# A change to a kernel

A Trainium2 kernel in raw Bass. Each change is traced through the code before it is run; then its result is given, and at the end why.

## The inputs

From the reference program:

~~~python
kernel_name = 'mk_decoder_preln_d1_seqx_r4_1e4f9d'
~~~

The reference program's inputs, by name, type and shape:

~~~text
x: float32 [2, 512, 1024]
ctx_4096: float32 [2, 1024, 1024]
L0_attn_q_codes: int32 [1024, 4096]
L0_attn_q_scales: float32 [8, 4096]
L0_attn_k_codes: int32 [1024, 1024]
L0_attn_k_scales: float32 [8, 1024]
L0_attn_v_codes: int32 [1024, 1024]
L0_attn_v_scales: float32 [8, 1024]
L0_attn_o_codes: int32 [4096, 1024]
L0_attn_o_scales: float32 [32, 1024]
L0_xattn_x1_scale: float32 [1]
L0_xattn_x1_zp: float32 [1]
L0_xattn_x2_scale: float32 [1]
L0_xattn_x2_zp: float32 [1]
L0_ffn_weight: float32 [1024, 1024]
~~~

## The kernel

This version passes the check below. Parts that the changes do not touch are left out, as marked.

~~~python
from contextlib import ExitStack
import numpy as np
import concourse.bass as bass
from concourse import mybir
ALU = mybir.AluOpType
ACT = mybir.ActivationFunctionType
AX_X = mybir.AxisListType.X
F32 = mybir.dt.float32
F16 = mybir.dt.float16
BF16 = mybir.dt.bfloat16
I32 = mybir.dt.int32
P = 128
B, S, D = 2, 512, 1024
NH, NKV, HD, GS = 32, 8, 128, 128
RF = NH // NKV
TT = B * S // P
TB = S // P
KB = D // P
CTX = 1024
NB = D // S
EPS = 1e-5
LN_AT_ONCE = 4
CODE_ZERO = 8.0
SOFT_SCALE = float(HD) ** -0.5
MASKED = -1e30
QMAX = 255.0
Q_MID = 128.0
ROUND = 1.5 * 2.0 ** 23
H_UP = 2.0 ** 10
W_UP = 2.0 ** 12
# ... lines 31 to 33 left out
PIECE = 512
CHUNK = 8 * PIECE
KV_CHUNKS = 4
KV_TILES = 8 * KV_CHUNKS
ROPE_KV = KV_TILES // 2
FIRST_PIECES = 8 * (KV_CHUNKS + 1)
N_PIECES = 8 * (KV_CHUNKS + 2 * NKV)
SLOTS = B * RF
N_SLOTS = NKV * SLOTS
# ... lines 43 to 52 left out
def slot_pieces(i, first, last):
    out, at = [], 0
    for s in range(SLOTS):
        for what in SLOT_PIECES.get(s, []):
            if what[0] == "Q" and s >= RF and last:
                continue
            if s == i and not (what[0] == "Q" and s < RF and first):
                out.append((at, what))
            at += 1
    return out
def piece_at(what, last=False):
    return next(at for s in range(SLOTS) for at, w in slot_pieces(s, False, last) if w == what)
# ... lines 65 to 69 left out
         + [("piece", m) for m in range(2, 6)] + [("roots", TB), ("tile", 0)]
# ... lines 71 to 74 left out
SCORE_AT = {3: 0, 2: 512, 0: 896, 1: 1024}
SCORE_COL = {3: 0, 2: 1, 0: 2, 1: 3}
PROB_UNITS = [[(0, 0)], [(1, 0), (3, 384)], [(2, 0)]]
PROB_AT = {0: 0, 1: 512, 3: 896, 2: 1024}
# ... lines 79 to 85 stand in the diff
        def psum(name):
            return ctx.enter_context(nc.psum_tensor(name, [P, 2, 512], F32))
        def sem(name):
            return ctx.enter_context(nc.semaphore(name))
        x_acc = sb("x_acc", [P, TT, D], F32)
        hT = sb("hT", [P, 2, KB, TT * P], F16)
        k_sb = sb("k_sb", [P, NKV, 2, B * S], F16)
        v_sb = sb("v_sb", [P, NKV, 2, TT, HD], F16)
        w_a = sb("w_a", [P, 2, CHUNK], F16)
# ... lines 95 to 98 left out
        q_sb = sb("q_sb", [P, 2, S], F16)
        rot = sb("rot", [P, S], F32)
        swapped = sb("swapped", [P, S], F32)
        cos_t = sb("cos_t", [P, S], F32)
# ... lines 103 to 108 stand in the diff
        stats = sb("stats", [P, LN_AT_ONCE, NB, 6], F32)
        mean_var = sb("mean_var", [P, LN_AT_ONCE, 2], F32)
        root = sb("root", [P, 4, LN_AT_ONCE], F32)
        neg_max = sb("neg_max", [P, 4], F32)
        row_sum = sb("row_sum", [P, 4], F32)
        row_inv = sb("row_inv", [P, 4], F32)
        scal = sb("scal", [P, 10], F32)
        ones_b = sb("ones_b", [P, P], BF16)
        ctx_raw = sb("ctx_raw", [P, S], F32)
# ... lines 118 to 122 left out
                    v_sb[:, :, :, :, :].rearrange("p h l t d -> p h l (t d)").bitcast(BF16)]
        hT32 = words(hT[:, :, :, :], "p l k t -> p (l k t)", 8)
        wf_raw, wf_sign = [hT32[:, r, :] for r in (0, 1, 5)], [hT32[:, r, :] for r in (2, 6)]
# ... lines 126 to 131 stand in the diff
        h3 = [stage_c[:, :, :].bitcast(F32).rearrange("p r n -> p (r n)"),
              stage_s[:, :, :].rearrange("p r n -> p (r n)")]
        h3_T = w_b[:, :, :].rearrange("p l n -> p (l n)").rearrange("p (r l k t) -> p r l k t", r=4, l=2, k=KB)
        bw_place = [(k_sb[:, 4:7, :, :], 0), (i2_place[1].bitcast(F16)[:, 4:7, :, :], 3),
                    (wa32[:, 0:2, :].bitcast(F16).rearrange("p r (l n) -> p r l n", l=2), 6)]
        def bw_T(k0, k1, l):
            place, first = bw_place[k0 // 3]
# ... lines 139 to 142 left out
        proj_ps, score_ps, probT_ps, out_ps = psum("proj_ps"), psum("score_ps"), psum("probT_ps"), psum("out_ps")
# ... lines 144 to 146 left out
        stage_landed = [sem(f"stage_landed{r}") for r in range(2)]
        piece_scaled = sem("piece_scaled")
        piece_hi = sem("piece_hi")
        piece_done = sem("piece_done")
        own = sem("own")
        own_act = sem("own_act")
        var_ready = sem("var_ready")
        root_ready = sem("root_ready")
        norm_ready = sem("norm_ready")
# ... lines 156 to 161 stand in the diff
        sin_done = sem("sin_done")
        rope_summed = sem("rope_summed")
        rope_hi = sem("rope_hi")
# ... lines 165 to 168 left out
        exp_done = sem("exp_done")
        inv_ready = sem("inv_ready")
# ... lines 171 to 177 left out
        o_done = sem("o_done")
# ... lines 179 to 181 left out
        ctx_landed = sem("ctx_landed")
        ctx_scaled = sem("ctx_scaled")
        ctx_shifted = sem("ctx_shifted")
        ctx_ready = sem("ctx_ready")
# ... lines 186 to 213 left out
        ctx_rows = ctx_in.rearrange("b (k p) d -> (b k) p d", p=P)
        wf_rows = ffn_w.rearrange("(k p) d -> k p d", p=P)
        def piece_region(what):
            kind, a, b = what
# ... lines 218 to 223 stand in the diff
            body(0)
            with eng.Fori(1, CTX_GROUPS + 1) as g:
                body(g, True)
# ... lines 227 to 229 left out
        def ctx_half(g, i):
            q = (g - 1) * SLOTS + i
            dst = i2_place[i // 4][:, bass.ds(g - 1, 1), (i // 2) % 2, (i % 2) * S:(i % 2 + 1) * S]
# ... lines 233 to 235 left out
        def _(sp):
            def load_piece(n, r):
                sp.dma_start(stage_c[:, r, :], codes[bass.ds(n, 1), :, :].rearrange("a p n -> (a p) n"))\
                    .then_inc(stage_landed[r], 16)
                sp.dma_start(stage_s[:, r, :],
                             scales[bass.ds(n, 1), :].broadcast_to([P, PIECE])).then_inc(stage_landed[r], 16)
            for t in range(TB):
                sp.dma_start(x_acc[:, t, :], x_rows[t]).then_inc(x_landed[t], 16)
            load_piece(0, 0)
            load_piece(1, 1)
            for t in range(TB, TT):
                sp.dma_start(x_acc[:, t, :], x_rows[t]).then_inc(x_landed[t], 16)
            with sp.Fori(1, N_PIECES // 2) as m:
# ... lines 249 to 255 stand in the diff
                sp.dma_start(wf_raw[t % 3], wf_rows[t]).then_inc(wf_landed[t % 3], 16)
            for t in range(TT):
                sp.wait_ge(y_ready, 2 * t + 2)
                sp.dma_start(out_rows[t], x_acc[:, t, :]).then_inc(out_stored, 16)
            sp.wait_ge(out_stored, 16 * TT)
        @block.tensor
        def _(pe):
# ... lines 263 to 266 left out
            def proj_tile(n, r, w_at, stat_is_weight, tok, swait):
                w, col = w_at
                if not (isinstance(n, int) and n < 2):
                    pe.wait_ge(proj_swapped, n - 1)
                    pe.wait_ge(proj_read, n - 1)
                pe.wait_ge(*swait)
                for kb in range(KB):
                    if stat_is_weight:
                        stat = lambda l: w[:, l, col + kb * P:col + (kb + 1) * P]
                        mov = lambda l: hT[:, l, kb, tok:tok + S]
                    else:
                        stat = lambda l: hT[:, l, kb, tok:tok + P]
                        mov = lambda l: w[:, l, col + kb * PIECE:col + (kb + 1) * PIECE]
                    last = three_products(proj_ps[:, r, :], stat, mov, kb == 0, kb == KB - 1)
                last.then_inc(proj_done, 1)
            def turn_h(t):
# ... lines 283 to 285 left out
                for u in range(2):
                    for k in range(4):
                        mm = pe.transpose(h_banks[t % 3][:, u, k * P:(k + 1) * P],
                                          hn[:, t % 4, (4 * u + k) * P:(4 * u + k + 1) * P], ident[:, :])
                    mm.then_inc(h_turned, 1)
# ... lines 291 to 301 left out
            pe.wait_ge(h_ready, 2 * TB)
            for n in range(TB):
                kv_tile(n)
                if n == 2:
                    for t in range(TB, TT - 1):
                        turn_h(t)
            turn_h(TT - 1)
# ... lines 309 to 322 stand in the diff
                    pe.wait_ge(proj_ready, p + (ROPE_KV + 1))
                if not (isinstance(p, int) and 3 * p + u < 2):
                    pe.wait_ge(exp_done, p * 3 + (u - 1))
                for qb, off in SCORE_UNITS[u]:
# ... lines 327 to 334 left out
                    mm = pe.matmul(o, q[1], k[0], start=False, stop=True)
                mm.then_inc(s_done, 1)
            def turn(p, i, u):
# ... lines 338 to 342 left out
                for kb, off in PROB_UNITS[u]:
                    for qb in range(kb, TB):
                        mm = pe.transpose(probT_ps[:, r, off + (qb - kb) * P:off + (qb - kb + 1) * P],
                                          prob[:, SCORE_AT[qb] + kb * P:SCORE_AT[qb] + (kb + 1) * P], ident[:, :])
                mm.then_inc(t_done, 1)
            def weigh(p, i, g, r):
# ... lines 349 to 351 left out
                for kb, l, m in order + [(0, 1, 0)]:
                    w = (TB - kb) * P
                    mm = pe.matmul(out_ps[:, r, kb * P:S],
                                   v_sb[:, bass.ds(g, 1), l, b * TB + kb, :].rearrange("p a d -> p (a d)"),
# ... lines 356 to 376 stand in the diff
                small = isinstance(p, int)
                if use == 0 and not (small and p < 2):
                    pe.wait_ge(ao_ready, min(p - 1, N_SLOTS) if small else p - 1)
                if use == 1 and not (small and p <= O_LAG):
                    pe.wait_ge(o_added, p * 2 + (-2 * O_LAG))
                if use == 2:
                    pe.wait_ge(o_added, p * 2 + (1 - 2 * O_LAG))
            def slot(g, i, after_o=lambda k: None):
                p = g * SLOTS + i
                known = isinstance(p, int)
                prev = (g, i - 1) if i else (g - 1, SLOTS - 1)
                nxt = (g, i + 1) if i < SLOTS - 1 else (g + 1, 0)
                has_prev = not (known and (p == 0 or p > N_SLOTS))
# ... lines 390 to 424 stand in the diff
                            pe.wait_ge(cc_ready, h + 1)
                        for k in range(KB):
                            mm = pe.matmul(proj_ps[:, h, :], ones_b[:, :], i2_tile(b * KB + k)[:, h * S:(h + 1) * S],
                                           start=(k == 0), stop=(k == KB - 1))
                        mm.then_inc(col_summed, 1)
            def turn_weights(t):
                pe.wait_ge(wf_ready, t + 1)
                banks = (score_ps, proj_ps)[t % 2]
                if t == 1:
                    pe.wait_ge(cc_ready, B * NB)
                if t >= 2:
                    pe.wait_ge(wf_split, 2 * t - 2)
                for u in range(2):
                    for k in range(4):
                        mm = pe.transpose(banks[:, u, k * P:(k + 1) * P],
                                          wf_out[:, t % 2, (4 * u + k) * P:(4 * u + k + 1) * P], ident[:, :])
                    mm.then_inc(wf_turned, 1)
            def turn_i1(t):
# ... lines 443 to 446 left out
                for k in range(KB):
                    mm = pe.transpose(i1_ps[:, k * P:(k + 1) * P], i1[:, t % 2, k * P:(k + 1) * P], ident_b[:, :])
                mm.then_inc(i1_turned, 1)
            def cross(t):
                b = t // TB
                pe.wait_ge(i1T_ready, t + 1)
                if t == 0:
                    pe.wait_ge(wf_split, 2 * KB)
                for h in range(NB):
                    if t >= 1:
                        pe.wait_ge(x2_ready, 2 * t - 1 + h)
                    for k in range(KB):
                        mm = pe.matmul(score_ps[:, h, :], i1_T[:, t % 2, k, :],
                                       i2_tile(b * KB + k)[:, h * S:(h + 1) * S],
                                       start=(k == 0), stop=(k == KB - 1))
                    mm.then_inc(xat_done, 1)
            def turn_h3(t):
                pe.wait_ge(h3_ready, t + 1)
                for u in range(2):
                    if t == 0:
                        pe.wait_ge(o_added, 2 * N_SLOTS)
                    else:
                        pe.wait_ge(h3_split, 2 * t - 1 + u)
                    for k in range(4):
                        mm = pe.transpose(out_ps[:, u, k * P:(k + 1) * P],
                                          h3[t % 2][:, (4 * u + k) * P:(4 * u + k + 1) * P], ident[:, :])
                    mm.then_inc(h3_turned, 1)
            def dense(t):
                pe.wait_ge(h3_split, 2 * t + 2)
                for h in range(NB):
                    if t >= 1:
                        pe.wait_ge(y_ready, 2 * t - 1 + h)
                    for k in range(KB):
# ... lines 480 to 486 stand in the diff
            each_group(pe, body)
            for i in range(O_LAG):
                if i == O_LAG - 1:
# ... lines 490 to 500 left out
        def _(act):
            act.dma_start(ident[:, :], ident_in).then_inc(const_landed, 16)
            act.dma_start(swapped[:, 0:P], mask_in).then_inc(const_landed, 16)
            act.dma_start(cos_t[:, :], rope_cos).then_inc(const_landed, 16)
            act.dma_start(sin_t[:, :], rope_sin).then_inc(const_landed, 16)
            act.dma_start(scal[:, 0:4], q_scalars.broadcast_to([P, 4])).then_inc(scal_landed, 16)
# ... lines 507 to 511 left out
            def piece(n, r, region, free=None):
                w, col = region
                act.wait_ge(piece_scaled, n + 1)
                if free is not None:
# ... lines 516 to 527 stand in the diff
                    act.wait_ge(*free)
                act.activation(dst, rot[:, :], ACT.Copy).then_inc(rope_hi, 1)
            def h_part(t):
# ... lines 531 to 535 left out
            def kv_piece(m):
                c, j = divmod(m, 8)
                piece(m, m % 2, ((w_a, w_b)[c % 2], j * PIECE), (proj_done, 8 * (c - 1)) if c >= 2 else None)
            def kv_part(n):
# ... lines 540 to 546 stand in the diff
                    act.activation(v_sb[:, (c - 2) * RF:(c - 1) * RF, 0, j, :],
                                   proj_ps[:, n % 2, :].rearrange("p (h d) -> p h d", h=RF), ACT.Copy,
                                   scale=1.0 / (H_UP * W_UP)).then_inc(proj_swapped, 1)
            for what, n in START:
                if what == "roots":
                    next_roots(TB)
                else:
# ... lines 554 to 564 stand in the diff
                r = (3 * i + u) % 2
                act.wait_ge(t_done, p * 3 + (u + 1))
                if u == 0 and not (isinstance(p, int) and p == 0):
                    act.wait_ge(pv_done, p)
                act.activation(probT[:, 0, UNIT_AT[u]:UNIT_AT[u] + UNIT_W[u]], probT_ps[:, r, 0:UNIT_W[u]],
                               ACT.Copy, scale=P_UP).then_inc(probT_hi, 1)
            def exps(p, i, u):
# ... lines 572 to 575 left out
                for qb, off in SCORE_UNITS[u]:
                    w, c = (qb + 1) * P, SCORE_COL[qb]
                    ins = act.activation(prob[:, SCORE_AT[qb]:SCORE_AT[qb] + w], score_ps[:, r, off:off + w], ACT.Exp,
# ... lines 579 to 596 stand in the diff
                pi = (i - 1) % SLOTS
                first, last = first_and_last(g)
                has_prev = not (known and (p == 0 or p > N_SLOTS))
                has_scores = not (known and p >= N_SLOTS)
                has_next = not (known and p >= N_SLOTS - 1)
                if with_ctx:
                    q, _ = ctx_half(g, i)
# ... lines 604 to 628 stand in the diff
                    pb = pi // RF
                    act.wait_ge(pv_done, p)
                    if not (known and p - 1 < SLOTS):
# ... lines 632 to 641 stand in the diff
                    slot(g, i, with_ctx)
            def weight_sums(t):
                act.wait_ge(wf_landed[t % 3], 16 * (t // 3 + 1))
# ... lines 645 to 669 left out
            def i1_T_part(t):
                act.wait_ge(i1_turned, t + 1)
                act.activation(i1_T[:, t % 2, :, :].rearrange("p k t -> p (k t)"),
                               probT_ps[:, 0, :].bitcast(BF16), ACT.Copy).then_inc(i1T_ready, 1)
# ... lines 674 to 704 left out
        def _(pool):
            def sine(n_rope, n):
                pool.wait_ge(proj_swapped, n + 1)
                pool.tensor_tensor(swapped[:, :], swapped[:, :], sin_t[:, :], ALU.mult).then_inc(sin_done, 1)
            def norm(qb):
                at, w, col = SCORE_AT[qb], (qb + 1) * P, SCORE_COL[qb]
                return pool.tensor_tensor(prob[:, at:at + w], prob[:, at:at + w],
                                          row_inv[:, col:col + 1].broadcast_to([P, w]), ALU.mult)
# ... lines 713 to 722 stand in the diff
                    if not (isinstance(p, int) and p >= N_SLOTS - 1):
                        sine(p + 17, p + (KV_TILES + 1))
                    pool.wait_ge(inv_ready, p * 2 + 2)
                    norm(1).then_inc(norm_done, 1)
            each_group(pool, body)
            for t in range(KB + 1):
# ... lines 729 to 732 left out
                if t >= 1:
                    pool.wait_ge(wf_diff, t)
                    pool.tensor_tensor(wf_out[:, (t - 1) % 2, :], wf_out[:, (t - 1) % 2, :], wf_raw[(t - 1) % 3],
                                       ALU.add).then_inc(wf_ready, 1)
        @block.vector
        def _(dve):
# ... lines 739 to 748 left out
            def row_roots(k, last):
# ... lines 750 to 753 left out
                dve.tensor_scalar(root[:, 0, 0:k], mean_var[:, 0:k, 1], EPS, None, ALU.add).then_inc(var_ready, 1)
# ... lines 755 to 758 left out
                then_own(dve.tensor_tensor(root[:, 3, 0:k], root[:, 3, 0:k], root[:, 2, 0:k], ALU.mult))
                then_own(dve.tensor_scalar(root[:, 3, 0:k], root[:, 3, 0:k], -0.5, 1.5, ALU.mult, ALU.add))
                then_own(dve.tensor_tensor(root[:, 3, 0:k], root[:, 3, 0:k], root[:, 2, 0:k], ALU.mult))
# ... lines 762 to 767 stand in the diff
                                         ALU.add, ALU.mult).then_inc(piece_scaled, 1)
            def piece_lo(n, r, region):
                w, col = region
# ... lines 771 to 781 stand in the diff
                dve.tensor_tensor(rot[:, :], rot[:, :], swapped[:, :], ALU.add).then_inc(rope_summed, 1)
# ... lines 783 to 788 stand in the diff
                for m in ms:
                    piece_lo(m, m % 2, ((w_a, w_b)[m // 8 % 2], m % 8 * PIECE))
            def kv_part(n):
# ... lines 792 to 798 stand in the diff
                    dve.wait_ge(proj_swapped, n + 1)
                    dve.scalar_tensor_tensor(
                        v_sb[:, (c - 2) * RF:(c - 1) * RF, 1, j, :],
                        proj_ps[:, n % 2, :].rearrange("p (h d) -> p h d", h=RF), 1.0 / (H_UP * W_UP),
                        v_sb[:, (c - 2) * RF:(c - 1) * RF, 0, j, :], ALU.mult, ALU.subtract)\
                        .then_inc(proj_read, 1)
            def h_stats(first):
                for c in range(TB):
                    dve.wait_ge(x_landed[first + c], 16)
                    ins = row_stats(c, first + c)
                row_roots(TB, ins)
            def h_norm(t):
                if t >= TB:
                    dve.wait_ge(h_turned, 2 * (t - TB) + 2)
                normalise(hn[:, t % TB, :], t, t % TB).then_inc(norm_ready, 1)
            def h_split(t):
                for u in range(2):
                    dve.wait_ge(h_hi, 2 * t + u + 1)
                    dve.scalar_tensor_tensor(hT[:, 1, 4 * u:4 * u + 4, t * P:(t + 1) * P],
                                             h_banks[t % 3][:, u, :].rearrange("p (k t) -> p k t", k=4), H_UP,
                                             hT[:, 0, 4 * u:4 * u + 4, t * P:(t + 1) * P],
                                             ALU.mult, ALU.subtract).then_inc(h_ready, 1)
# ... lines 821 to 835 left out
            dve.tensor_scalar(scal[:, 7:8], scal[:, 3:4], -1.0, Q_MID, ALU.mult, ALU.add)
            dve.tensor_scalar(scal[:, 8:9], scal[:, 3:4], -float(CTX), Q_MID * CTX, ALU.mult, ALU.add)
            dve.tensor_tensor(scal[:, 9:10], scal[:, 0:1], scal[:, 2:3], ALU.mult)
# ... lines 839 to 849 stand in the diff
                rope_lo(p + 16, q_sb[:, 0, :], q_sb[:, 1, :])
            def probT_lo(p, i, u):
                at, w = UNIT_AT[u], UNIT_W[u]
                dve.wait_ge(probT_hi, p * 3 + (u + 1))
                dve.scalar_tensor_tensor(probT[:, 1, at:at + w], probT_ps[:, (3 * i + u) % 2, 0:w], P_UP,
                                         probT[:, 0, at:at + w], ALU.mult, ALU.subtract).then_inc(probT_ready, 1)
            def maxima(p, i, units):
                cols = []
                for u in units:
                    dve.wait_ge(s_done, p * 3 + (u + 1))
                    for qb, off in SCORE_UNITS[u]:
                        c = SCORE_COL[qb]
                        cols.append(c)
                        ins = dve.tensor_reduce(neg_max[:, c:c + 1], score_ps[:, (3 * i + u) % 2, off:off + (qb + 1) * P],
                                                AX_X, ALU.max)
                ins.then_inc(max_raw, 1)
                dve.wait_ge(max_raw, p * 2 + (1 if 0 in units else 2))
                lo, hi = min(cols), max(cols) + 1
                dve.tensor_scalar(neg_max[:, lo:hi], neg_max[:, lo:hi], -SOFT_SCALE, None, ALU.mult)\
                    .then_inc(max_ready, 1)
            def o_add(p, i, k):
                t = (2 * (i - O_LAG) + k) % 16
                tb, nh = TB * (t // 8) + t % 4, (t // 4) % 2
                dve.wait_ge(o_done, p * 2 + (k + 1 - 2 * O_LAG))
                xs = x_acc[:, tb, nh * S:(nh + 1) * S]
                dve.scalar_tensor_tensor(xs, out_ps[:, (3 * i + 2 * k) % 2, :], 1.0 / (O_UP * W_UP), xs,
                                         ALU.mult, ALU.add).then_inc(o_added, 1)
            def slot(g, i, after_o=lambda k: None, with_ctx=False):
                p = g * SLOTS + i
                known = isinstance(p, int)
                pi = (i - 1) % SLOTS
                first, last = first_and_last(g)
                has_prev = not (known and (p == 0 or p > N_SLOTS))
# ... lines 883 to 943 stand in the diff
                for i in range(SLOTS):
                    slot(g, i, with_ctx=with_ctx)
            def weight_diff(t):
                col = t % 2
# ... lines 948 to 952 left out
                dve.scalar_tensor_tensor(wf_out[:, col, :], wf_sign[col], sums[:, 2 + col:3 + col], wf_raw[t % 3],
                                         ALU.mult, ALU.subtract).then_inc(wf_diff, 1)
# ... lines 955 to 965 left out
            def column_part():
                for b in range(B):
                    for h in range(NB):
                        dve.wait_ge(col_summed, b * NB + h + 1)
                        dve.tensor_scalar(cc[:, b, h * S:(h + 1) * S], proj_ps[:, h, :], scal[:, 8:9], scal[:, 6:7],
                                          ALU.add, ALU.mult).then_inc(cc_ready, 1)
# ... lines 972 to 1019 left out
            for t in range(TT):
# ... lines 1021 to 1023 left out
                last = row_stats(0, t)
                if more:
                    last = row_stats(1, t + 2)
# ... lines 1027 to 1039 left out
def _pairs_apart(w):
    r, n = w.shape
    return w.reshape(r, n // HD, HD // 2, 2).transpose(0, 1, 3, 2).reshape(r, n)
def _stream(q, k, v, o, rows):
    q, k = _pairs_apart(q), _pairs_apart(k)
    def heads(w, h, half):
        t = w[:, h * HD:(h + 1) * HD].reshape(KB, rows, HD)[half * 4:half * 4 + 4]
        return t.transpose(1, 0, 2).reshape(rows, PIECE)
    pieces = []
# ... lines 1049 to 1070 left out
def kernel(**inputs):
# ... lines 1072 to 1076 left out
    cos, sin = _rope_tables()
    rows, cols = np.arange(P)[:, None], np.arange(P)[None, :]
    arrays = {
        "x": a["x"],
# ... lines 1081 to 1086 stand in the diff
        "rope_cos": cos,
        "rope_sin": sin,
        "ident": (rows == cols).astype(np.float32),
        "mask": np.where(cols > rows, np.float32(MASKED), np.float32(0.0)),
# ... lines 1091 to 1099 left out
~~~

## The check

Each version is built for the chip and then run in the instruction-level simulator with its race detector on. The run must end, and the outputs must be finite and agree with the reference within bounds. A version can fail by a data race, a semaphore race, a deadlock, NaN or inf, wrong values, a read of memory that it has not written, or a refusal by the build. The simulator fills memory that was never written with NaN and refuses most reads of bytes that still belong to an earlier tile.

## Change 1, to the kernel above

~~~diff
--- before.py
+++ after.py
@@ -79,7 +79,9 @@
 PROB_W = 1280
 UNIT_AT = [0, 512, 1024]
 UNIT_W = [512, 512, 256]
-def build(nc, x_in, ctx_in, codes, scales, q_scalars, ffn_w, rope_cos, rope_sin, ident_in, mask_in, out):
+BY_ACT = (0, 2, 4)
+BY_DVE = (1, 3, 5, 6, 7)
+def build(nc, x_in, ctx_in, codes, scales, q_scales, q_scalars, ffn_w, rope_cos, rope_sin, ident_in, mask_in, out):
     with ExitStack() as ctx:
         def sb(name, shape, dt):
             return ctx.enter_context(nc.sbuf_tensor(name, shape, dt))
@@ -103,6 +105,7 @@
         sin_t = sb("sin_t", [P, S], F32)
         stage_c = sb("stage_c", [P, 2, PIECE], I32)
         stage_s = sb("stage_s", [P, 2, PIECE], F32)
+        q_scale_now = sb("q_scale_now", [P, 2, KB], F32)
         ident = sb("ident", [P, P], F32)
         ident_b = sb("ident_b", [P, P], BF16)
         mask_b = sb("mask_b", [P, P], BF16)
@@ -126,6 +129,9 @@
         wf_out, xn = hT32[:, 3:5, :], [prob[:, 0:D], hT32[:, 6, :]]
         i1 = hT32[:, 7, :].bitcast(BF16).rearrange("p (r n) -> p r n", r=2)
         wa32 = words(w_a[:, :, :], "p l n -> p (l n)", 4)
+        q_acc, q_part = wa32[:, 2, 0:S], [wa32[:, 2, S:2 * S], wa32[:, 3, 0:S]]
+        q_scale_flat = wa32[:, 3, S:S + NH * KB]
+        q_scale = q_scale_flat.rearrange("p (g n) -> p g n", g=NKV)
         cc = wa32[:, 2:4, :]
         i1_T = probT[:, :, :].rearrange("p l n -> p (l n)")[:, 0:2 * D].bitcast(BF16).rearrange(
             "p (r k t) -> p r k t", r=2, k=KB)
@@ -156,6 +162,12 @@
         h_turned = sem("h_turned")
         h_hi = sem("h_hi")
         h_ready = sem("h_ready")
+        q_scale_landed = sem("q_scale_landed")
+        q_scale_ready = sem("q_scale_ready")
+        q_done = sem("q_done")
+        q_taken = sem("q_taken")
+        q_summed = sem("q_summed")
+        q_added = sem("q_added")
         proj_done = sem("proj_done")
         proj_swapped = sem("proj_swapped")
         proj_read = sem("proj_read")
@@ -218,6 +230,10 @@
             return (w_a, (2 * a + b) * PIECE) if kind == "Q" else (w_b, (TB * a + b) * PIECE)
         def body_base(g):
             return g * PER_BODY + BODY_BASE
+        def cut_index(g, what):
+            return g * (TB * NB) + (8 * KV_CHUNKS + TB * what[1] + what[2])
+        def q_free(g, i, what):
+            return (g if i >= RF else g - 1) * (SLOTS * KB) + (RF + what[1] + 1) * KB
         def first_and_last(g):
             return isinstance(g, int) and g == 0, isinstance(g, int) and g == NKV - 1
         def each_group(eng, body):
@@ -249,7 +265,7 @@
                 for r in range(2):
                     sp.wait_ge(piece_done, m * 2 + (r - 1))
                     load_piece(m * 2 + r, r)
-            sp.wait_ge(proj_done, KV_TILES + N_SLOTS)
+            sp.wait_ge(q_done, KB * N_SLOTS)
             for t in range(KB):
                 if t >= 3:
                     sp.wait_ge(wf_ready, t - 2)
@@ -309,14 +325,30 @@
             pe.wait_ge(h_ready, 2 * TT)
             for n in range(TB, KV_TILES):
                 kv_tile(n)
-            def q_tile(p, i, g):
+            def q_block(p, i, g, kb):
                 h, b = i % RF, i // RF
                 if isinstance(g, int) and g == 0:
                     ready = 8 * KV_CHUNKS + 2 * h + 2
                 else:
                     base = body_base(g) if h >= 2 else body_base(g - 1)
                     ready = base + (piece_at(("Q", h, 1)) + 1)
-                proj_tile(p + KV_TILES, i % 2, (w_a, h * KB * P), True, b * S, (piece_done, ready))
+                if kb == 0:
+                    pe.wait_ge(piece_done, ready)
+                if kb < 2:
+                    if isinstance(p, int) and p == 0:
+                        pe.wait_ge(proj_swapped, KV_TILES - 1 + kb)
+                        pe.wait_ge(proj_read, KV_TILES - 1 + kb)
+                    else:
+                        pe.wait_ge(q_summed, p * 5 + (kb - 1))
+                elif kb % 2:
+                    pe.wait_ge(q_summed, p * 5 + kb // 2)
+                else:
+                    pe.wait_ge(q_taken, p * 3 + kb // 2)
+                col = h * KB * P + kb * P
+                for l in range(2):
+                    mm = pe.matmul(proj_ps[:, kb % 2, :], w_a[:, 0, col:col + P], hT[:, l, kb, b * S:(b + 1) * S],
+                                   start=l == 0, stop=l == 1)
+                mm.then_inc(q_done, 1)
             def scores(p, i, g, u):
                 b, r = i // RF, (3 * i + u) % 2
                 if u == 0:
@@ -356,21 +388,22 @@
                                    probT[:, m, PROB_AT[kb]:PROB_AT[kb] + w],
                                    start=(kb, l, m) == (0, 0, 0), stop=(kb, l, m) == (0, 1, 0))
                 mm.then_inc(pv_done, 1)
-            def o_tile(g, i, k, r):
+            def o_tile(g, i, k, r, heads):
                 t = (2 * (i - O_LAG) + k) % 16
                 b, nh, tb = t // 8, (t // 4) % 2, t % 4
                 back = (i - O_LAG) // RF
-                if k == 0:
+                if k == 0 and 0 in heads:
                     pe.wait_ge(ao_ready, g * SLOTS + RF * (back + 1))
                     if b == 0:
                         lastg = isinstance(g, int) and (g if i >= O_LAG else g - 1) == NKV - 1
                         gb = g if i >= O_LAG else g - 1
                         pe.wait_ge(piece_done, body_base(gb) + (piece_at(("O", nh, RF - 1), lastg) + 1))
-                for h in range(RF):
+                for h in heads:
                     mm = three_products(out_ps[:, r, :], lambda l: ao[:, b, h, l, tb * P:(tb + 1) * P],
                                         lambda l: w_b[:, l, (nh * RF + h) * PIECE:(nh * RF + h + 1) * PIECE],
                                         h == 0, h == RF - 1)
-                mm.then_inc(o_done, 1)
+                if RF - 1 in heads:
+                    mm.then_inc(o_done, 1)
             def out_bank(i, use):
                 return (3 * i + use) % 2
             def wait_out_bank(p, use):
@@ -390,35 +423,45 @@
                 has_scores = not (known and p >= N_SLOTS)
                 has_next = not (known and p >= N_SLOTS - 1)
                 has_o = not (known and p < O_LAG)
+                blocks = iter(range(KB if has_next else 0))
+                def next_blocks():
+                    for _ in range(2):
+                        kb = next(blocks, None)
+                        if kb is not None:
+                            q_block(p + 1, nxt[1], nxt[0], kb)
                 if has_prev:
                     turn(p - 1, prev[1], 0)
                     turn(p - 1, prev[1], 1)
+                next_blocks()
                 if has_scores:
                     scores(p, i, g, 0)
                     scores(p, i, g, 1)
+                next_blocks()
                 if has_prev:
                     turn(p - 1, prev[1], 2)
-                if has_next:
-                    q_tile(p + 1, nxt[1], nxt[0])
-                elif has_scores:
+                if has_scores and not has_next:
                     column_sums()
+                if has_o:
+                    wait_out_bank(p, 0)
+                    o_tile(g, i, 0, out_bank(i, 0), (0, 1))
+                next_blocks()
+                if has_o:
+                    o_tile(g, i, 0, out_bank(i, 0), (2, 3))
+                    after_o(0)
+                next_blocks()
                 if has_scores:
                     scores(p, i, g, 2)
-                if has_o:
-                    wait_out_bank(p, 0)
-                    o_tile(g, i, 0, out_bank(i, 0))
-                    after_o(0)
                 if has_prev:
                     wait_out_bank(p, 1)
                     weigh(p - 1, prev[1], prev[0], out_bank(i, 1))
                 if has_o:
                     wait_out_bank(p, 2)
-                    o_tile(g, i, 1, out_bank(i, 2))
+                    o_tile(g, i, 1, out_bank(i, 2), range(RF))
                     after_o(1)
             def column_sums():
                 pe.wait_ge(scal_ready, 1)
                 pe.wait_ge(ctx_ready, 2 * B * KB)
-                pe.wait_ge(proj_read, KV_TILES + N_SLOTS)
+                pe.wait_ge(q_summed, 5 * N_SLOTS)
                 for b in range(B):
                     for h in range(NB):
                         if b:
@@ -480,7 +523,8 @@
                         mm = three_products(proj_ps[:, h, :], lambda l: h3_T[:, t % 2, l, k, :],
                                             lambda l: bw_T(k, k + 1, l)[:, 0, h * S:(h + 1) * S], k == 0, k == KB - 1)
                     mm.then_inc(ffn_done, 1)
-            q_tile(0, 0, 0)
+            for kb in range(KB):
+                q_block(0, 0, 0, kb)
             def body(g, with_ctx=False):
                 for i in range(SLOTS):
                     slot(g, i)
@@ -516,12 +560,11 @@
                     act.wait_ge(*free)
                 act.activation(w[:, 0, col:col + PIECE], stage_s[:, r, :], ACT.Copy, scale=W_UP)\
                     .then_inc(piece_hi, 1)
-            def swap(n, r, rope_n):
-                act.wait_ge(proj_done, n + 1)
+            def swap(src, rope_n):
                 if rope_n is not None:
                     act.wait_ge(rope_summed, rope_n)
-                act.activation(swapped[0:64, :], proj_ps[64:128, r, :], ACT.Copy)
-                act.activation(swapped[64:128, :], proj_ps[0:64, r, :], ACT.Copy).then_inc(proj_swapped, 1)
+                act.activation(swapped[0:64, :], src[64:128, :], ACT.Copy)
+                act.activation(swapped[64:128, :], src[0:64, :], ACT.Copy).then_inc(proj_swapped, 1)
             def rope_part(n_rope, dst, free=None):
                 act.wait_ge(rope_summed, n_rope + 1)
                 if free is not None:
@@ -540,7 +583,8 @@
                 c, j = divmod(n, 8)
                 if c < 2:
                     head, tok = c * RF + j % RF, (j // RF) * S
-                    swap(n, n % 2, n if n else None)
+                    act.wait_ge(proj_done, n + 1)
+                    swap(proj_ps[:, n % 2, :], n if n else None)
                     rope_part(n, k_sb[:, head, 0, tok:tok + S])
                 else:
                     act.wait_ge(proj_done, n + 1)
@@ -554,11 +598,25 @@
                     {"split": h_part, "piece": kv_piece, "tile": kv_part}.get(what, lambda n: None)(n)
             kv_piece(TB + 8)
             for n in range(TB, KV_TILES):
-                if n + 9 < FIRST_PIECES:
+                if n + 9 < 8 * KV_CHUNKS:
                     kv_piece(n + 9)
                 kv_part(n)
-            def q_swap(p, i):
-                swap(p + KV_TILES, i % 2, p + 16)
+                if n == 8 * KV_CHUNKS - 6:
+                    act.wait_ge(proj_done, 8 * (KV_CHUNKS - 1))
+                    act.dma_start(q_scale_flat, q_scales).then_inc(q_scale_landed, 16)
+            def q_take(p, i, kb):
+                act.wait_ge(q_done, p * KB + (kb + 1))
+                if kb == 0:
+                    act.wait_ge(q_scale_ready, p + 1)
+                    act.wait_ge(proj_swapped, p + KV_TILES)
+                    act.wait_ge(proj_read, p + KV_TILES)
+                elif not (isinstance(p, int) and p == 0):
+                    act.wait_ge(q_added, p * 2 + (kb // 2 - 2))
+                act.activation(q_part[kb // 2 - 1] if kb else q_acc, proj_ps[:, kb % 2, :], ACT.Copy,
+                               scale=q_scale_now[:, i % 2, kb:kb + 1]).then_inc(q_taken, 1)
+            def q_swap(p):
+                act.wait_ge(q_summed, p * 5 + 5)
+                swap(q_acc, p + 16)
             def q_hi(p, first):
                 rope_part(p + 16, q_sb[:, 0, :], None if first else (s_done, p * 3))
             def probT_part(p, i, u):
@@ -579,18 +637,14 @@
                                          bias=neg_max[:, c:c + 1], scale=SOFT_SCALE,
                                          accum_out=row_sum[:, c:c + 1])
                 ins.then_inc(exp_done, 1)
-            def cut_piece(g, i, at, what):
-                if what[0] == "O":
-                    if isinstance(g, int) and g == 0:
-                        free = (proj_done, KV_TILES)
-                    elif what[1] == 0:
-                        free = (o_done, g * 16 + (-4))
-                    else:
-                        free = (o_done, g * 16)
+            def cut_piece(g, at, what):
+                if isinstance(g, int) and g == 0:
+                    free = (proj_done, KV_TILES)
+                elif what[1] == 0:
+                    free = (o_done, g * 16 + (-4))
                 else:
-                    gg = g if i >= RF else g - 1
-                    free = (proj_done, gg * SLOTS + (KV_TILES + RF + what[1] + 1))
-                piece(body_base(g) + at, at % 2, piece_region(what), free)
+                    free = (o_done, g * 16)
+                piece(cut_index(g, what), at % 2, piece_region(what), free)
             def slot(g, i, with_ctx=False):
                 p = g * SLOTS + i
                 known = isinstance(p, int)
@@ -604,25 +658,31 @@
                     tile = ctx_rows[bass.ds((g - 1) * 4 + i // 2, 1), :, (i % 2) * S:(i % 2 + 1) * S]
                     act.dma_start(ctx_raw[:, :], tile.rearrange("a p n -> (a p) n")).then_inc(ctx_landed, 16)
                 if has_prev:
-                    for u in range(3):
-                        probT_part(p - 1, pi, u)
+                    probT_part(p - 1, pi, 0)
+                    probT_part(p - 1, pi, 1)
+                if has_next:
+                    q_take(p + 1, (i + 1) % SLOTS, 0)
+                    q_take(p + 1, (i + 1) % SLOTS, 2)
+                if has_prev:
+                    probT_part(p - 1, pi, 2)
                 if has_scores:
                     exps(p, i, 0)
                     exps(p, i, 1)
-                    to_cut = [(g, i, at, what) for at, what in slot_pieces(i, first, last)]
-                    for one in to_cut[:2]:
-                        cut_piece(*one)
+                if has_next:
+                    q_take(p + 1, (i + 1) % SLOTS, 4)
+                if has_scores:
+                    for at, what in slot_pieces(i, first, last):
+                        if what[0] == "O":
+                            cut_piece(g, at, what)
                 if with_ctx:
                     act.wait_ge(ctx_landed, q * 16 + 16)
                     act.activation(ctx_raw[:, :], ctx_raw[:, :], ACT.Identity, scale=scal[:, 5:6],
                                    bias=scal[:, 3:4]).then_inc(ctx_scaled, 1)
                 if has_next:
-                    q_swap(p + 1, (i + 1) % SLOTS)
+                    q_swap(p + 1)
                 if has_scores:
                     exps(p, i, 2)
-                if has_next:
-                    q_hi(p + 1, False)
-                elif has_scores:
+                if not has_next and has_scores:
                     weight_sums(0)
                     weight_sums(1)
                 if has_prev:
@@ -632,10 +692,11 @@
                         act.wait_ge(o_done, g * 16 + (8 * pb - 8) if i else g * 16 - 12)
                     act.activation(ao[:, pb, pi % RF, 0, :], out_ps[:, (3 * i + 1) % 2, :], ACT.Copy,
                                    scale=O_UP / P_UP).then_inc(ao_hi, 1)
-                if has_scores:
-                    for one in to_cut[2:]:
-                        cut_piece(*one)
-            q_swap(0, 0)
+                if has_next:
+                    q_hi(p + 1, False)
+            for kb in BY_ACT:
+                q_take(0, 0, kb)
+            q_swap(0)
             q_hi(0, True)
             def body(g, with_ctx=False):
                 for i in range(SLOTS):
@@ -713,10 +774,19 @@
             pool.wait_ge(const_landed, 16 * 4)
             for n in range(16):
                 sine(n, n)
+            def q_add(p, j):
+                pool.wait_ge(q_taken, p * 3 + (j + 2))
+                pool.wait_ge(q_summed, p * 5 + (j + 2))
+                pool.tensor_tensor(q_acc, q_acc, q_part[j], ALU.add).then_inc(q_added, 1)
+            q_add(0, 0)
+            q_add(0, 1)
             sine(16, KV_TILES)
             def body(g, with_ctx=False):
                 for i in range(SLOTS):
                     p = g * SLOTS + i
+                    if not (isinstance(p, int) and p >= N_SLOTS - 1):
+                        q_add(p + 1, 0)
+                        q_add(p + 1, 1)
                     pool.wait_ge(inv_ready, p * 2 + 1)
                     for qb in (3, 2, 0):
                         norm(qb)
@@ -762,6 +832,12 @@
             def normalise(dst, t, c):
                 return dve.tensor_scalar(dst, x_acc[:, t, :], mean_var[:, c, 0:1], root[:, 3, c:c + 1],
                                          ALU.subtract, ALU.mult)
+            def q_codes(n, r, region, free):
+                w, col = region
+                dve.wait_ge(stage_landed[r], (n - r) * 16 + 32)
+                dve.wait_ge(*free)
+                dve.tensor_scalar(w[:, 0, col:col + PIECE], stage_c[:, r, :], -CODE_ZERO, None, ALU.add)\
+                    .then_inc(piece_done, 1)
             def piece_scale(n, r):
                 dve.wait_ge(stage_landed[r], (n - r) * 16 + 32)
                 dve.scalar_tensor_tensor(stage_s[:, r, :], stage_c[:, r, :], -CODE_ZERO, stage_s[:, r, :],
@@ -771,11 +847,10 @@
                 dve.wait_ge(piece_hi, n + 1)
                 dve.scalar_tensor_tensor(w[:, 1, col:col + PIECE], stage_s[:, r, :], W_UP, w[:, 0, col:col + PIECE],
                                          ALU.mult, ALU.subtract).then_inc(piece_done, 1)
-            def rope_cos(n, n_rope, r):
-                dve.wait_ge(proj_swapped, n + 1)
+            def rope_cos(n_rope, src):
                 if not (isinstance(n_rope, int) and n_rope == 0):
                     dve.wait_ge(proj_ready, n_rope)
-                dve.tensor_tensor(rot[:, :], proj_ps[:, r, :], cos_t[:, :], ALU.mult).then_inc(proj_read, 1)
+                dve.tensor_tensor(rot[:, :], src, cos_t[:, :], ALU.mult).then_inc(proj_read, 1)
             def rope_sum(n, n_rope):
                 dve.wait_ge(sin_done, n_rope + 1)
                 dve.wait_ge(proj_read, n + 1)
@@ -783,6 +858,11 @@
             def rope_lo(n_rope, hi, lo):
                 dve.wait_ge(rope_hi, n_rope + 1)
                 dve.tensor_tensor(lo, rot[:, :], hi, ALU.subtract).then_inc(proj_ready, 1)
+            def q_scales_of(g, i):
+                col = (i % RF) * KB
+                dve.tensor_scalar(q_scale_now[:, i % 2, :],
+                                  q_scale[:, bass.ds(g, 1), col:col + KB].rearrange("p a k -> p (a k)"),
+                                  W_UP, None, ALU.mult).then_inc(q_scale_ready, 1)
             def kv_pieces(ms):
                 for m in ms:
                     piece_scale(m, m % 2)
@@ -792,7 +872,8 @@
                 c, j = divmod(n, 8)
                 if c < 2:
                     head, tok = c * RF + j % RF, (j // RF) * S
-                    rope_cos(n, n, n % 2)
+                    dve.wait_ge(proj_swapped, n + 1)
+                    rope_cos(n, proj_ps[:, n % 2, :])
                     rope_sum(n, n)
                     rope_lo(n, k_sb[:, head, 0, tok:tok + S], k_sb[:, head, 1, tok:tok + S])
                 else:
@@ -839,11 +920,30 @@
             dve.memset(ones_b[:, :], 1.0).then_inc(scal_ready, 1)
             kv_pieces([TB + 8, TB + 9])
             for n in range(TB, KV_TILES):
-                if TB < n < FIRST_PIECES - 9:
-                    kv_pieces([n + 9])
+                m = n + 9
+                if TB < n and m < 8 * KV_CHUNKS:
+                    kv_pieces([m])
+                elif 8 * KV_CHUNKS <= m < FIRST_PIECES:
+                    q_codes(m, m % 2, (w_a, m % 8 * PIECE), (proj_done, 8 * (KV_CHUNKS - 1)))
+                if n == KV_TILES - 1:
+                    dve.wait_ge(q_scale_landed, 16)
+                    q_scales_of(0, 0)
+                    q_scales_of(0, 1)
                 kv_part(n)
-            def q_cos(p, i):
-                rope_cos(p + KV_TILES, p + 16, i % 2)
+            def q_sum_block(p, i, kb):
+                dve.wait_ge(q_done, p * KB + (kb + 1))
+                if kb == 1:
+                    dve.wait_ge(q_scale_ready, p + 1)
+                    dve.wait_ge(q_taken, p * 3 + 1)
+                elif kb in (3, 7):
+                    dve.wait_ge(q_summed, p * 5 + (kb + 1) // 2 + (kb == 7) - 1)
+                else:
+                    dve.wait_ge(q_added, p * 2 + (kb - 4))
+                dve.scalar_tensor_tensor(q_acc, proj_ps[:, kb % 2, :], q_scale_now[:, i % 2, kb:kb + 1], q_acc,
+                                         ALU.mult, ALU.add).then_inc(q_summed, 1)
+            def q_cos(p):
+                dve.wait_ge(q_summed, p * 5 + 5)
+                rope_cos(p + 16, q_acc)
             def q_sum(p):
                 rope_sum(p + KV_TILES, p + 16)
             def q_lo(p):
@@ -883,61 +983,74 @@
                 has_scores = not (known and p >= N_SLOTS)
                 has_next = not (known and p >= N_SLOTS - 1)
                 has_o = not (known and p < O_LAG)
+                def q_sum_blocks(*kbs):
+                    if has_next:
+                        for kb in kbs:
+                            q_sum_block(p + 1, (i + 1) % SLOTS, kb)
+                pieces = slot_pieces(i, first, last) if has_scores else []
+                to_cut = [(body_base(g) + at, at % 2, what) for at, what in pieces if what[0] == "O"]
+                plain = [(body_base(g) + at, at % 2, what) for at, what in pieces if what[0] == "Q"]
                 if has_prev:
                     probT_lo(p - 1, pi, 0)
                     probT_lo(p - 1, pi, 1)
+                if not (known and p >= N_SLOTS - 2):
+                    q_scales_of(g if i < SLOTS - 2 else g + 1, (i + 2) % SLOTS)
+                q_sum_blocks(1)
                 if has_scores:
                     maxima(p, i, (0, 1))
+                q_sum_blocks(3)
                 if has_prev:
                     probT_lo(p - 1, pi, 2)
+                for n, r, what in to_cut:
+                    piece_scale(n, r)
+                q_sum_blocks(5)
                 if has_scores:
-                    todo = [(body_base(g) + at, at % 2, piece_region(what)) for at, what in slot_pieces(i, first, last)]
-                    for n, r, region in todo[:2]:
-                        piece_scale(n, r)
                     dve.wait_ge(exp_done, p * 3 + 2)
                     dve.reciprocal(row_inv[:, 0:3], row_sum[:, 0:3]).then_inc(inv_ready, 1)
-                    for n, r, region in todo[:2]:
-                        piece_lo(n, r, region)
+                for n, r, what in to_cut:
+                    piece_lo(cut_index(g, what), r, piece_region(what))
+                if has_o:
+                    o_add(p, i, 0)
+                    after_o(0)
+                q_sum_blocks(6, 7)
+                if has_scores and not has_next:
+                    column_part()
+                if has_scores:
+                    maxima(p, i, (2,))
+                if has_next:
+                    q_cos(p + 1)
+                if has_scores:
+                    dve.wait_ge(exp_done, p * 3 + 3)
+                    dve.reciprocal(row_inv[:, 3:4], row_sum[:, 3:4]).then_inc(inv_ready, 1)
                 if with_ctx:
                     q, dst = ctx_half(g, i)
                     dve.wait_ge(ctx_scaled, q + 1)
                     dve.tensor_scalar(ctx_raw[:, :], ctx_raw[:, :], 0.0, ROUND, ALU.max, ALU.add)\
                         .then_inc(ctx_shifted, 1)
-                    dve.wait_ge(ctx_shifted, q + 1)
-                    dve.tensor_scalar(dst, ctx_raw[:, :], ROUND + QMAX, ROUND + Q_MID, ALU.min, ALU.subtract)\
-                        .then_inc(ctx_ready, 1)
-                if has_scores and not has_next:
-                    column_part()
-                if has_scores:
-                    maxima(p, i, (2,))
-                if has_next:
-                    q_cos(p + 1, (i + 1) % SLOTS)
-                if has_scores:
-                    dve.wait_ge(exp_done, p * 3 + 3)
-                    dve.reciprocal(row_inv[:, 3:4], row_sum[:, 3:4]).then_inc(inv_ready, 1)
                 if has_next:
                     q_sum(p + 1)
                 elif has_scores:
                     weight_diff(0)
                     weight_diff(1)
-                if has_o:
-                    o_add(p, i, 0)
-                    after_o(0)
-                if has_next:
-                    q_lo(p + 1)
+                if with_ctx:
+                    dve.wait_ge(ctx_shifted, q + 1)
+                    dve.tensor_scalar(dst, ctx_raw[:, :], ROUND + QMAX, ROUND + Q_MID, ALU.min, ALU.subtract)\
+                        .then_inc(ctx_ready, 1)
                 if has_prev:
                     dve.wait_ge(ao_hi, p)
                     dve.scalar_tensor_tensor(ao[:, pi // RF, pi % RF, 1, :], out_ps[:, (3 * i + 1) % 2, :],
                                              O_UP / P_UP, ao[:, pi // RF, pi % RF, 0, :],
                                              ALU.mult, ALU.subtract).then_inc(ao_ready, 1)
-                if has_scores:
-                    for n, r, region in todo[2:]:
-                        piece_scale(n, r)
-                        piece_lo(n, r, region)
+                if has_next:
+                    q_lo(p + 1)
+                for n, r, what in plain:
+                    q_codes(n, r, piece_region(what), (q_done, q_free(g, i, what)))
                 if has_o:
                     o_add(p, i, 1)
                     after_o(1)
-            q_cos(0, 0)
+            for kb in BY_DVE:
+                q_sum_block(0, 0, kb)
+            q_cos(0)
             q_sum(0)
             q_lo(0)
             def body(g, with_ctx=False):
@@ -1081,6 +1194,7 @@
         "ctx": a["ctx_4096"],
         "codes": _stream(w["q_codes"], w["k_codes"], w["v_codes"], w["o_codes"], P),
         "scales": _stream(w["q_scales"], w["k_scales"], w["v_scales"], w["o_scales"], 1)[:, 0, :],
+        "q_scales": _pairs_apart(w["q_scales"]).reshape(KB, NH, HD).transpose(2, 1, 0).reshape(HD, NH * KB),
         "q_scalars": np.concatenate([a[f"L0_xattn_{k}"].reshape(1) for k in ("x1_scale", "x1_zp", "x2_scale", "x2_zp")]
                                     ).reshape(1, 4),
         "ffn_w": a["L0_ffn_weight"],
~~~

### Trace

1. The hunks in order.
- Constants and signature: `BY_ACT`, `BY_DVE`, input `q_scales`.
- SBUF: `q_scale_now` is [P,2,8] F32. `q_acc`, `q_part` and `q_scale_flat` are views in rows 2 and 3 of `wa32`.
- Semaphores: `q_scale_landed`, `q_scale_ready`, `q_done`, `q_taken`, `q_summed`, `q_added`.
- Helpers: `cut_index`, `q_free`. SP now waits `q_done` 512.
- PE: `q_tile` becomes `q_block`, eight blocks over two `proj_ps` banks. `o_tile` is split by heads. The slot is reordered, and `column_sums` waits `q_summed`.
- ACT: `swap` takes a source, and `q_take` and the scale DMA are new. Q pieces are no longer cut, and `q_hi` moves.
- Pool: `q_add`.
- DVE: `q_codes`, `q_scales_of`, `q_sum_block`. `rope_cos` takes a source. The slot is reordered, `column_part` and `o_add(p, i, 0)` included.
- Host: array `q_scales`.

2. Do the new views overlay live data? `w_a` holds 16384 bytes a partition, so each `wa32` row is 4096 bytes and rows 2 and 3 are its l=1 half. `q_acc` takes row 2 words 0..511, the parts take row 2 words 512..1023 and row 3 words 0..511, and the scales take row 3 words 512..767. The last l=1 reader is KV tile 23. The scale DMA waits `proj_done` 24, and `q_take` kb 0 waits `proj_swapped` 32 at p=0. Q codes now use l=0 only. This closes.

3. Is the arithmetic the same? Scales transposed to [HD, NH*KB] put head h, block kb at column 8h+kb, which matches `(i % RF) * KB` inside group g. Codes minus 8 are small integers, exact in F16. The scale carries `W_UP`, and hT is the same moving operand at both levels. The product keeps its former scaling.

4. Is each `proj_ps` bank free when a block writes it? At p=0, kb 0 and 1 wait 31 and 32 on both KV counters. For later p, kb 0 waits `q_summed` 5p-1, which is block 6 of the previous tile, and kb 1 waits 5p, block 7. Blocks 2, 4, 6 wait `q_taken` 3p+1, +2, +3. Blocks 3, 5, 7 wait `q_summed` 5p+1, +2, +3. Each names the reader of block kb-2.

5. Is the `q_acc` chain ordered? ACT writes kb 0 and DVE kb 1 waits `q_taken` 3p+1. DVE kb 3 waits `q_summed` 5p+1. Pool part 0 waits 5p+2, and DVE kb 5 waits `q_added` 2p+1. Pool part 1 waits 5p+3, kb 6 waits `q_added` 2p+2, and kb 7 waits 5p+4. The rope readers wait 5p+5. The next tile's kb 0 waits `proj_swapped` and `proj_read` p+33, so both readers have passed. The parts are reused after `q_added` 2p-1 and 2p. Each link has its line.

6. Are the scale values ordered? Two `q_scales_of` precede tile 0, and slot p prepares tile p+2. Tile p's takes are finished, since kb 6 of that tile waited for both adds. Ready count p+1 suffices. This closes.

7. Piece counters: cut pieces run to 31, and DVE at n=23..30 converts m=32..39 by `q_codes`. Tile 23 needs only `proj_swapped` 22, `proj_read` 22 and `piece_done` 24, so the `proj_done` 24 wait before `kv_part(23)` can be met. `cut_index(0, ("O",0,0))` is 32, next after the KV cuts. `q_free` counts eight blocks per tile up to head h of the second batch. The slot placement in `SLOT_PIECES` is left out, so whether every piece arrives early enough for the moved consumers cannot be settled here.

8. Middle slot, for a cycle. PE: turns 0, 1; blocks 0, 1; scores 0, 1; blocks 2, 3; turn 2; half an O tile; blocks 4, 5; the other half; blocks 6, 7; scores 2. DVE sum 1 precedes the maxima, and sum 3 precedes `probT_lo` 2. Sum 5 needs block 5, whose O half uses `ao_ready` from the previous slot. `o_add` 0 follows the whole O tile and precedes sums 6, 7, while PE blocks 6, 7 do not wait for it. ACT take 4 follows exps 1. Piece placement apart, no cycle appears.

9. The last scoring slot, p=63 (`N_SLOTS`=64), takes a different branch: `has_next` is false and `has_scores` true. PE, after turn 2, runs `column_sums()`, and only then `wait_out_bank(p, 0)` and `o_tile(g, i, 0, ...)`. Can `column_sums` finish alone? For b=0 it fills the two `proj_ps` banks and increments `col_summed` to 2. For b=1 it meets `if b:` and `pe.wait_ge(cc_ready, h + 1)`, so it needs `cc_ready` 1.

10. Who raises `cc_ready`? In the printed lines only `column_part`, after `col_summed` b*NB+h+1. In the new DVE slot it stands after `if has_o: o_add(p, i, 0)`. That `o_add` waits `o_done` at 2*63+1-2*O_LAG = 127-2*O_LAG. Slots up to 62 supply 2*(63-O_LAG) = 126-2*O_LAG, so the missing increment is slot 63's `o_tile` k=0. PE issues that after `column_sums`.

11. Could another path break this circle? `has_o` is true unless p < `O_LAG`, and `for i in range(O_LAG)` drains the lag in tail slots below `SLOTS`=8, so 63 is beyond it. Splitting by heads does not help: both halves follow `column_sums`, and `o_done` is raised with head 3. The removed DVE order had `column_part` before maxima 2 and `o_add` 0 near the end, so PE could pass. In the new order PE waits for `cc_ready` 1, DVE waits for `o_done`, and each increment lies behind the other's wait in program order.

12. Space: `q_scale_now` adds 64 bytes a partition. The full total cannot be formed because some allocations are left out.

13. Weighing: the block chain, the overlays and the scaling close. `SLOT_PIECES` leaves a lesser doubt about piece timing. The crossed wait at slot 63 is independent of it and holds on every schedule, with no wrong data forecast before it. The forecast is a hang at the column sums.

Verdict before the run: it deadlocks (chance of passing: 4 in 100).

### Result

The version failed with a data race.

~~~text
RaceCondition: Single-core race (core 0)
WRITE(ctx_raw) without proper synchronization with prior op READ(ctx_raw) which is DVE instruction #427, but this WRITE is only synchronized with DVE instructions through #426. The current op is SDMA packets on HWDGE queue of Activation (qActDynamicHW) engines 0,1,2,3,4,5,6,7,8,9,10,11,12,13,14,15 (#7 on engine 0).
Prior Instruction I-10315 : DVE TensorScalarPtr out=[dt.bfloat16@k_sb_set:R[DVE_tmp_10313][[16384, 128], [1, 512]]] in=[dt.float32@ctx_raw_set:[[512, 128], [1, 512]], 12583167, 12583040] op0=AluOpType.min reverse0=False op1=AluOpType.subtract reverse1=False apply_transpose=False is_tensor_scalar_addr=False is_scalar_tensor_tensor=False is_tensor_tensor_scan=False negate_second_output=False  update:S[ctx_ready]++1
Current Instruction I-6681 : ACT DMACopy out=[dt.float32@ctx_raw_set:[[512, 128], [1, 512]], R64[Activation_bcreg0_lo:Activation_bcreg0_hi]] in=[dt.float32@in_ctx_dram_set:R[Activation_tmp_6679][[1024, 128], [1, 512]], R64[Activation_bcreg0_lo:Activation_bcreg0_hi]] queue=qActDynamicHW mode=Copy oob_is_err=True cce_op=AluOpType.bypass single_packet=False ant_dge_precooked=True  update:S[ctx_landed]+=16
~~~

## Why change 1 failed

Another version passed the same check. Against the failing version:

~~~diff
--- before.py
+++ after.py
@@ -1009,33 +1009,33 @@
                     dve.reciprocal(row_inv[:, 0:3], row_sum[:, 0:3]).then_inc(inv_ready, 1)
                 for n, r, what in to_cut:
                     piece_lo(cut_index(g, what), r, piece_region(what))
+                if has_scores and not has_next:
+                    column_part()
                 if has_o:
                     o_add(p, i, 0)
                     after_o(0)
                 q_sum_blocks(6, 7)
-                if has_scores and not has_next:
-                    column_part()
                 if has_scores:
                     maxima(p, i, (2,))
                 if has_next:
                     q_cos(p + 1)
-                if has_scores:
-                    dve.wait_ge(exp_done, p * 3 + 3)
-                    dve.reciprocal(row_inv[:, 3:4], row_sum[:, 3:4]).then_inc(inv_ready, 1)
                 if with_ctx:
                     q, dst = ctx_half(g, i)
                     dve.wait_ge(ctx_scaled, q + 1)
                     dve.tensor_scalar(ctx_raw[:, :], ctx_raw[:, :], 0.0, ROUND, ALU.max, ALU.add)\
                         .then_inc(ctx_shifted, 1)
+                if has_scores:
+                    dve.wait_ge(exp_done, p * 3 + 3)
+                    dve.reciprocal(row_inv[:, 3:4], row_sum[:, 3:4]).then_inc(inv_ready, 1)
+                if with_ctx:
+                    dve.wait_ge(ctx_shifted, q + 1)
+                    dve.tensor_scalar(dst, ctx_raw[:, :], ROUND + QMAX, ROUND + Q_MID, ALU.min, ALU.subtract)\
+                        .then_inc(ctx_ready, 1)
                 if has_next:
                     q_sum(p + 1)
                 elif has_scores:
                     weight_diff(0)
                     weight_diff(1)
-                if with_ctx:
-                    dve.wait_ge(ctx_shifted, q + 1)
-                    dve.tensor_scalar(dst, ctx_raw[:, :], ROUND + QMAX, ROUND + Q_MID, ALU.min, ALU.subtract)\
-                        .then_inc(ctx_ready, 1)
                 if has_prev:
                     dve.wait_ge(ao_hi, p)
                     dve.scalar_tensor_tensor(ao[:, pi // RF, pi % RF, 1, :], out_ps[:, (3 * i + 1) % 2, :],
~~~

`ctx_raw` is one buffer. At each slot's start ACT issues `act.dma_start(ctx_raw[:, :], ...)` with no wait of its own on `ctx_ready`. The order came only from ACT's waits on DVE in the previous slot.

Before the change, DVE's last read (`ROUND + QMAX, ROUND + Q_MID, ALU.min, ALU.subtract`) stood ahead of `q_sum`, so ACT's wait in `q_hi` (`act.wait_ge(rope_summed, n_rope + 1)`) covered it. The change puts that read directly after `q_sum(p + 1)`. ACT's last DVE wait before the next load is still that one. It covers DVE through #426, by the printed order the `rope_summed` add; the read is #427. The message names exactly this pair.

The repair moves the `ctx_shifted` wait and the min/subtract ahead of `q_sum`. This restores the order through `rope_summed` and cures it, since VectorE's queue is strict FIFO and its increments fire on completion, as the Trainium skill's PSUM page states.

The rule is in the skill's overview: engines synchronize only through semaphores. A chip is exposed too, as the load may overwrite values still being read. DMA start latency may often hide it; not run.

The trace in hindsight. No step visited `ctx_raw`. Step 1 noted for ACT that `q_hi` moves and for DVE that the slot is reordered, naming only `column_part` and `o_add(p, i, 0)`, and step 8 walked a middle slot for a cycle only, leaving out the context load and its three consumers. It was assumed that moving the `ctx_ready` instruction changed nothing for ACT.

Two printed facts showed the fault: `act.dma_start(ctx_raw` has no wait before it, and ACT's new slot ends in `q_hi(p + 1, False)`, whose `rope_summed` increment now precedes DVE's last read.

Step 13's "no wrong data forecast before it" was therefore false, because this pair already arises in the groups with `with_ctx`, before slot 63.

The crossed wait of steps 9 to 11 recounts correctly: PE needs `cc_ready` 1, and DVE needs `o_done` 127-2*O_LAG. That hang was not run in the failing version. The passing version does not have it, since `column_part()` now precedes `o_add(p, i, 0)`.

To carry over. When a reordering moves the last reader of a single-buffered tile, find the wait that lets the next DMA overwrite it. If that wait is on another instruction's semaphore, check that the reader still precedes that instruction.
